# A change to a kernel

A Trainium2 kernel in raw Bass. Each change is traced through the code before it is run; then its result is given, and at the end why.

## The inputs

The reference program's inputs, by name, type and shape:

~~~text
L0_attn_x: float32 [2, 1024, 128]
L0_attn_w_down_q: float32 [64, 128]
L0_attn_w_down_kv: float32 [64, 128]
L0_attn_w_up_q: float32 [1024, 64]
L0_attn_w_up_k: float32 [1024, 64]
L0_attn_w_up_v: float32 [1024, 64]
L0_attn_w_out: float32 [128, 1024]
L0_attn_ln_scale: float32 [128]
L0_attn_ln_bias: float32 [128]
L0_ffn_gate_w: float32 [128, 8]
L0_ffn_gate_b: float32 [8]
L0_ffn_w1: float32 [8, 128, 512]
L0_ffn_b1: float32 [8, 512]
L0_ffn_w2: float32 [8, 512, 128]
L0_ffn_b2: float32 [8, 128]
L0_c: float32 [2, 128]
L0_wmod: float32 [128, 768]
~~~

## The kernel

This version passes the check below. Parts that the changes do not touch are left out, as marked.

~~~python
from contextlib import ExitStack
import numpy as np
import concourse.bass as bass
from concourse import mybir
ALU = mybir.AluOpType
ACT = mybir.ActivationFunctionType
AX = mybir.AxisListType
F32 = mybir.dt.float32
F32R = mybir.dt.float32r
I32 = mybir.dt.int32
P = 128
B, S, D = 2, 1024, 128
H, DH, LAT = 16, 64, 64
NT = B * S // P
TB = S // P
HP = H // 2
NPAIR = B * HP
HALF = 512
QUART = 256
NSTEP = 2 * TB
NGRP = NSTEP // 2
NMAX = 2 * TB
E, F = 8, 512
NSL = TB + E - 1
GS = 3
NY = 14
NG = B * NSL // GS
# ... lines 28 to 34 stand in the diff
WIDE_UNITS = [(1, 0), (0, 0), (1, 1), (0, 1)]
def ge(eng, sem, value):
    if value > 0:
        eng.wait_ge(sem, value)
def build(nc, t, out):
    ctx = ExitStack()
    with ctx:
        def sb(name, shape, dt=F32):
            return ctx.enter_context(nc.sbuf_tensor(name, shape, dt))
        def pb(name, shape=(P, HALF), dt=F32):
            return ctx.enter_context(nc.psum_tensor(name, list(shape), dt))
        def sem(name):
            return ctx.enter_context(nc.semaphore(name))
        x_sb = sb("x_sb", [P, NT, D])
        h0_row = sb("h0", [P, NT, ROW])
        h0 = h0_row[:, :, 0:D]
        hn = sb("hn", [P, NT, D])
        hT = sb("hT", [P, B * S])
        cq = sb("cq", [P, B * S], F32R)
        ck = sb("ck", [P, B * S], F32R)
        c_all = sb("c_all", [P, NT, LAT])
        ident = sb("ident", [P, P])
        ones = sb("ones", [P, 64])
        wmod_sb = sb("wmod_sb", [P, 6 * D])
        wd_sb = sb("wd_sb", [P, 2, 2 * LAT])
        c_col = sb("c_col", [P, B])
        c_e = sb("c_e", [P, 3, B])
        c_rep = sb("c_rep", [P, B, P])
        mod = sb("mod", [P, B, 6, D])
        lns = sb("lns", [P, 2])
        bst = sb("bst", [P, NT, 6])
        mv = sb("mv", [P, NT, 2])
        sd = sb("sd", [P, 2, NT])
        shift = sb("shift", [P, TB])
        big = sb("big", [P, 2 * S + FOLD + 4 * P + HALF + 6 * HALF + 2 * HALF])
        at = [0]
        def part(size):
            at[0] += size
            return big[:, at[0] - size:at[0]]
        rot = part(2 * S).rearrange("p (a n) -> p a n", a=2)
        w_first = part(FOLD)
        wu = part(4 * P).rearrange("p (w a c) -> p w a c", w=2, a=2)
        tmp = part(HALF)
        acc = part(6 * HALF).rearrange("p (b h n) -> p b h n", b=3, h=2)
        rr = part(2 * HALF).rearrange("p (a n) -> p a n", a=2)
        w2_all = big[:, 0:F * E].rearrange("p (e n) -> p e n", e=E)
        ring = big[:, F * E:F * E + 2 * GS * WROW].rearrange("p (i n) -> p i n", n=WROW)
        cos_sb, sin_sb = rot[:, 0, :], rot[:, 1, :]
        wh = sb("wh", [P, 2, 2, 2, P], F32R)
        wl = sb("wl", [P, 2, 2, 2, P], F32R)
        q_hi = sb("q_hi", [P, 3, S], F32R)
        q_lo = sb("q_lo", [P, 3, S], F32R)
        k_hi = sb("k_hi", [P, 3, S], F32R)
        k_lo = sb("k_lo", [P, 3, S], F32R)
        hi_of, lo_of = (q_hi, k_hi), (q_lo, k_lo)
        one_row = sb("one_row", [P, P], F32R)
        neg_row = sb("neg_row", [P, 2, S], F32R)
        probs = sb("probs", [P, 4, 2, HALF])
        mx = sb("mx", [P, 2, 2, TB])
        nm = sb("nm", [P, 2, 2, 4], F32R)
        den = sb("den", [P, HALF])
        denc = sb("denc", [P, 2, 2, 4])
        rc = sb("rc", [P, 2, 2, 4])
        rc_col = sb("rc_col", [P, 2, 8])
        head_row = sb("head_row", [P, 2])
        ou = sb("ou", [P, 3, HALF])
        h2T = sb("h2T", [P, S])
        xs_row = sb("xs_row", [P, 2, GS, ROW])
        moe = sb("moe", [P, 2 * GS + 2, D])
        hid_sb = sb("hid_sb", [P, 2, HALF])
        rt_sb = sb("rt_sb", [P, 12, TB * E])
        rd_dram = nc.dram_tensor("rd_dram", [2, 2, HALF], F32, kind="Internal").ap()
        xs_dram = [nc.dram_tensor(f"xs_dram{b}", [NSL * P, ROW], F32, kind="Internal").ap() for b in range(B)]
        flat = lambda a: a.rearrange("p a n -> p (a n)")
        p_flat = probs[:].rearrange("p s h n -> p (s h n)")
        wuv_sb = w_first[0:64, 0:H * LAT].rearrange("p (h l) -> p h l", h=H)
        wo_sb = p_flat[0:64, 0:H * D].rearrange("p (h d) -> p h d", h=H)
        g_tmp, g_abs = [probs[:, 2 + n, 0, :].rearrange("p (b m d) -> p b m d", b=B, m=2) for n in range(2)]
        g_raw = w_first[:, 0:HP * D]
        turn_a = [hid_sb[:, n, :] for n in range(2)] + [rr[:, 0, :], acc[:, 2, 0, :]]
        turn_b = [h2T[:, n * HALF:(n + 1) * HALF] for n in range(2)] + [rr[:, 1, :], acc[:, 2, 1, :]]
        latent_raw = [moe[:].rearrange("p a d -> p (a d)")[64:128, n * HALF:(n + 1) * HALF] for n in range(2)]
        latent_raw.append(xs_row[:].rearrange("p g t d -> p (g t d)")[64:128, 0:HALF])
        latent_raw.append(rt_sb[:].rearrange("p a d -> p (a d)")[64:128, 0:HALF])
        g_all = hT[:].rearrange("p (b j d) -> p b j d", b=B, d=D)
        h2, xw = hn, h0
        w1_sb = [ring[:, i, 0:F] for i in range(2 * GS)]
        b1_sb = [ring[:, i, F:F + F // P] for i in range(2 * GS)]
        b2_sb = [ring[:, i, F + F // P:WROW] for i in range(2 * GS)]
        ys = [moe[:, n, :] for n in range(2 * GS)]
        ys += [c_all[:].rearrange("p t d -> p (t d)")[:, n * D:(n + 1) * D] for n in range(NY - 2 * GS)]
        xT = [moe[:, 2 * GS + n, :] for n in range(2)]
        hid = [hid_sb[:, n, :] for n in range(2)]
# ... lines 128 to 134 stand in the diff
        rev = sb("rev", [P, E])
        thr = sb("thr", [P, TB])
        tix = sb("tix", [P, NSL])
        again = sb("again", [P, E * TB])
        rs = sb("rs", [P, 12, TB])
        cn = sb("cn", [P, 6, E])
        cmp3 = sb("cmp3", [P, E, NSL])
# ... lines 142 to 147 stand in the diff
        ps_o = pb("ps_o")
        ps_x = pb("ps_x")
        signals = {
            "cond_exp": "exp(-c) is there (scalar)",
            "cond_wide": "silu(c) as equal columns (vector)",
            "mod_product": "a part of the modulations is in PSUM (tensor)",
            "mod_copied": "and in SBUF (scalar)",
            "mod_scales": "1 is added to the scales (vector)",
            "gates": "the gates are kept away from zero (vector)",
            "residual": "a batch's x has its gated first block input (gpsimd)",
            "g_product": "half of the folded output weights is in PSUM (tensor)",
            "g_copied": "and in SBUF (scalar)",
            "g_gated": "one batch's, times its gate (gpsimd)",
            "var_ready": "variances of a batch's tokens, before the attention (vector)",
            "dev_ready": "their roots (scalar)",
            "inv_ready": "the inverse roots of batch 1's and its shifts (vector)",
            "norm0": "batch 0's x is normalised (vector)",
            "norm1": "batch 1's x is normalised (scalar)",
            "modulated": "a step of batch 1's modulation (gpsimd)",
            "tile_norm": "a tile's second normalisation, batch 0 (vector)",
            "tile_norm_1": "the same for batch 1 (scalar)",
            "features_T": "four tiles transposed (tensor)",
            "features": "and scaled and biased in SBUF (scalar)",
            "latent_product": "a part of the latents (tensor)",
            "latent_hi": "its upper bits (scalar)",
            "latent_lo": "its lower bits (batch 0: vector, batch 1: gpsimd)",
            "latent_copied": "batch 1: the whole of it is in SBUF (scalar)",
            "value_product": "a batch's latents with tokens on partitions (tensor)",
            "values": "and in SBUF (scalar)",
            "constants": "vector's constants",
            "tables": "gpsimd's constants",
            "pool_step": "gpsimd's steps that read each other",
            "vector_step": "vector's steps that read each other",
            "weights_split": "a step of the split of a pair's up projections (gpsimd)",
            "up_product": "a part of q or k and its swapped twin are in PSUM (tensor)",
            "turned": "a product with cos or sin (vector)",
            "rotated": "their sum: a part of the rotated q or k, in PSUM (vector)",
            "upper": "its upper bits (scalar)",
            "lower": "its lower bits; its banks are free (vector)",
            "up_copied": "pair 1: a part and its twin are in SBUF (scalar)",
            "pool_turned": "pair 1: a product with cos or sin (gpsimd)",
            "pool_rotated": "pair 1: their sum (gpsimd)",
            "pool_upper": "pair 1: its upper bits (scalar)",
            "pool_lower": "pair 1: its lower bits (gpsimd)",
            "max_product": "both heads' scores of 128 queries for the maxima (tensor)",
            "max_reduced": "their rows' maxima (vector)",
            "max_row": "both heads' maxima of half the queries, negated (vector)",
            "scores": "both heads' scores of a step, less the maximum (tensor)",
            "probs": "their probabilities (scalar)",
            "sums": "values times a step's probabilities, both heads (tensor)",
            "added": "a step is in the sums of probabilities (gpsimd)",
            "den_product": "a pair's denominators; half of the last pair's (tensor)",
            "den_read": "and read (scalar)",
            "den_columns": "half of the last pair's, queries on partitions (tensor)",
            "inverses": "denominators inverted (vector)",
            "sums_copied": "latent sums of half a pair are in SBUF (scalar)",
            "divided": "and divided (vector)",
            "out_product": "half a pair's share of the output (tensor)",
# ... lines 206 to 235 left out
        x_in = [sem(f"x_in{b}") for b in range(B)]
# ... lines 237 to 239 left out
        zeros_out, scattered = sem("zeros_out"), sem("scattered")
# ... lines 241 to 243 left out
        placed = [sem(f"placed{n}") for n in range(NY)]
        base_out = [sem(f"base_out{b}") for b in range(B)]
# ... lines 246 to 303 left out
        def _(pe):
            pe.wait_ge(s["cond_wide"], 1)
            pe.wait_ge(wmod_in, 16)
            for b in range(B):
                for n in range(2):
                    nc.tensor.matmul(ps_s[:, 2 * b + n, 0:3 * D], c_rep[:, b, :], wmod_sb[:, n * 3 * D:(n + 1) * 3 * D],
# ... lines 310 to 324 left out
            def latent(n):
                b, half, w = n // 4, n % 4 // 2, n % 2
                pe.wait_ge(s["features"], 2 * b + half + 1)
                nc.tensor.matmul(C_BANK[n], wd_sb[:, w, :], hT[:, b * S + half * HALF:b * S + (half + 1) * HALF],
# ... lines 329 to 335 left out
            def up(q, u):
# ... lines 337 to 353 left out
                src = (cq, ck)[w][:, b * S + c.start:b * S + c.stop]
# ... lines 355 to 549 left out
            def slots_T(i, k):
# ... lines 551 to 554 left out
                nc.tensor.transpose(ps_s[:, 2, 0:P], xs_row[:, g % 2, i % GS, 0:D], ident[:]).then_inc(s["slots_T"], 1)
# ... lines 556 to 568 left out
            def down_e(i, k):
                pe.wait_ge(s["hidden"], k + 1)
                ge(pe, s["y_copied"], k)
                for c in range(4):
                    ins = nc.tensor.matmul(ps_s[:, 3, 0:D], hid[i % 2][:, c * P:(c + 1) * P],
                                           w2_all[:, expert[k], c * P:(c + 1) * P], start=(c == 0), stop=(c == 3 and k >= T_DVE))
                if k < T_DVE:
                    ins = nc.tensor.matmul(ps_s[:, 3, 0:D], ones_sq[0:1, :], b2_sb[i][0:1, :], start=False, stop=True)
# ... lines 577 to 596 left out
        def _(act):
            act.wait_ge(c_in, 16)
            nc.scalar.activation(c_e[:, 0, :], c_col[:], ACT.Exp, scale=-1.0).then_inc(s["cond_exp"], 1)
            def root(n):
                act.wait_ge(s["var_ready"], n)
                ts = slice(0, TB) if n <= 2 else slice(TB, NT)
                nc.scalar.activation(sd[:, 1, ts], sd[:, 0, ts], ACT.Sqrt).then_inc(s["dev_ready"], 1)
            root(1)
            for n in range(4):
                act.wait_ge(s["mod_product"], n + 1)
                dst = mod[:, n // 2, 3 * (n % 2):3 * (n % 2) + 3, :].rearrange("p a d -> p (a d)")
                nc.scalar.copy(dst, ps_s[:, n, 0:3 * D]).then_inc(s["mod_copied"], 1)
            def normalised(dst, src, n):
                act.wait_ge(s["inv_ready"], n + 1)
                for k in range(TB, NT):
# ... lines 612 to 627 left out
            def latent_upper(n):
                half, w = divmod(n % 4, 2)
                c = (n // 4) * S + half * HALF
# ... lines 631 to 709 left out
            for p in range(NPAIR):
                for g in range(NGRP):
                    if p > 0 and g == (2 if p == LAST else 1):
                        den_out(p - 1, ps_s[:, 2, :])
                    if g == 5 and p == LAST:
                        den_out(p, ps_m[:, 0, :])
                    if g == 0 and 2 <= p + 1 <= LAST:
                        upper(p + 1, NGRP - 1)
                    if g > 0 and p + 2 <= LAST:
                        upper(p + 2, g - 1)
                    expo(p, 2 * g)
                    expo(p, 2 * g + 1)
                    if g == 0 and p > 0:
                        o_out(p - 1, 1)
                    if g == 4:
                        o_out(p, 0)
                    if p == HP + 2 and g in (3, 4, 5, 6):
                        h2_rows(range(2 * g - 6, 2 * g - 4))
                    if p == LAST - 1 and g in (1, 2):
                        h2T_out(0, g - 1)
                    if p == LAST and g == 0:
                        exp_logits(0)
            den_out(LAST, ps_m[:, 1, :], 1)
            o_out(LAST, 1)
            def hidden(i, k):
                act.wait_ge(s["hidden_product"], k + 1)
                ge(act, s["y_product"], k - 1)
                for c in range(4):
                    ins = nc.scalar.activation(hid[i % 2][:, c * P:(c + 1) * P], ps_s[:, i % 2, c * P:(c + 1) * P], ACT.Relu,
                                               bias=b1_sb[i][:, c:c + 1])
                ins.then_inc(s["hidden"], 1)
            def slots_out(i, k):
                act.wait_ge(s["slots_T"], k + 1)
                ge(act, s["hidden_product"], k - 1)
                nc.scalar.copy(xT[i % 2], ps_s[:, 2, 0:P]).then_inc(s["slots_in"], 1)
            def y_out(i, k):
                act.wait_ge(s["y_product"], k + 1)
                nc.scalar.copy(ys[k % NY], ps_s[:, 3, 0:D]).then_inc(s["y_copied"], 1)
            slots_out(0, 0)
            for k in range(NA * GS):
                if k + 1 < NA * GS:
                    slots_out((k + 1) % (2 * GS), k + 1)
                hidden(k % (2 * GS), k)
                if 0 < k <= T_DVE:
                    y_out((k - 1) % (2 * GS), k - 1)
                if k in T_FEAT:
                    h2T_out(1, T_FEAT.index(k))
                if k == T_LOG:
                    exp_logits(1)
            for k in range(NA * GS, NG * GS):
                hidden(k % (2 * GS), k)
        @block.gpsimd
        def _(pool):
            V = nc.gpsimd
            V.memset(ident[:], 0.0).then_inc(s["pool_step"], 1)
            pool.wait_ge(s["pool_step"], 1)
            V.affine_select(out=ident[:], in_=ident[:], compare_op=ALU.not_equal, fill=1.0, base=0,
                            pattern=[[-1, P]], channel_multiplier=1).then_inc(s["tables"], 1)
            V.memset(ones_sq[:], 1.0)
# ... lines 769 to 775 stand in the diff
            V.affine_select(out=tri[:], in_=ones_sq[:], compare_op=ALU.is_gt, fill=0.0, base=0,
                            pattern=[[1, P]], channel_multiplier=-1)
            V.iota(rev[:], [[-1, E]], base=E, channel_multiplier=0, allow_small_or_imprecise_dtypes=True)
            V.iota(thr[:], [[P, TB]], base=0, channel_multiplier=0, allow_small_or_imprecise_dtypes=True)
            V.iota(tix[:], [[1, NSL]], base=0, channel_multiplier=0,
                   allow_small_or_imprecise_dtypes=True).then_inc(s["tables"], 1)
            def split(q):
                pool.wait_ge(up_in, 16 * (q + 1))
                if q >= 2:
                    pool.wait_ge(s["up_product"], n_up(q - 2, 3 if q < 4 else 7))
                tiles = lambda a: a.rearrange("p w a c -> p (w a) c")
                hi, lo, whole = tiles(wh[:, q % 2, :, :, :]), tiles(wl[:, q % 2, :, :, :]), tiles(wu[:])
                one = ones_sq[:].unsqueeze(1).to_broadcast([P, 4, P])
                V.tensor_tensor(hi, whole, one, ALU.mult).then_inc(s["weights_split"], 1)
                pool.wait_ge(s["weights_split"], 2 * q + 1)
                V.tensor_tensor(lo, whole, hi.bitcast(F32), ALU.subtract).then_inc(s["weights_split"], 1)
            pool.wait_ge(s["norm0"], 1)
            split(0)
            def wide(b, m):
                return mod[:, b, m:m + 1, :].to_broadcast([P, TB, D])
            def gated(b):
                pool.wait_ge(s["g_copied"], 2)
                pool.wait_ge(s["value_product"], b + 1)
                V.tensor_tensor(g_all[:, b, :, :], g_raw.rearrange("p (j d) -> p j d", d=D),
                                mod[:, b, 2:3, :].to_broadcast([P, HP, D]), ALU.mult).then_inc(s["g_gated"], 1)
            def residual(b, step):
                tb = slice(b * TB, (b + 1) * TB)
                if step == 0:
                    pool.wait_ge(s["tile_norm_1" if b else "tile_norm"], TB)
                    V.tensor_tensor(h0[:, tb, :], h0[:, tb, :], wide(b, 2), ALU.mult).then_inc(s["residual"], 1)
                else:
                    pool.wait_ge(s["residual"], 2 * b + 1)
                    V.tensor_tensor(x_sb[:, tb, :], x_sb[:, tb, :], h0[:, tb, :], ALU.add).then_inc(s["residual"], 1)
            def modulate(step):
                hb = h0[:, TB:NT, :]
                if step == 0:
                    pool.wait_ge(s["norm1"], 1)
                    pool.wait_ge(s["mod_scales"], 1)
                else:
                    pool.wait_ge(s["modulated"], 1)
                V.tensor_tensor(hb, hb, wide(1, 1 - step), (ALU.mult, ALU.add)[step]).then_inc(s["modulated"], 1)
            pool.wait_ge(s["tile_norm"], TB)
            split(1)
            modulate(0)
            modulate(1)
            def latent_lower(n):
                half, w = divmod(n % 4, 2)
                c = slice((n // 4) * S + half * HALF, (n // 4) * S + (half + 1) * HALF)
                dst = (cq, ck)[w][64:128, c]
                pool.wait_ge(s["latent_copied"], n - 3)
                V.tensor_tensor(dst, latent_raw[n - 4], dst.bitcast(F32), ALU.subtract).then_inc(s["latent_lo"], 1)
            def turn_1(u):
                w, c = unit_columns(1, u)
                a, b = turn_a[u], turn_b[u]
                if u == 0:
                    pool.wait_ge(rot_in, 32)
                pool.wait_ge(s["up_copied"], u + 1)
                V.tensor_tensor(a, a, cos_sb[:, c], ALU.mult).then_inc(s["pool_turned"], 1)
                V.tensor_tensor(b, b, sin_sb[:, c], ALU.mult).then_inc(s["pool_turned"], 1)
                pool.wait_ge(s["pool_turned"], 2 * u + 2)
                V.tensor_tensor(a, a, b, ALU.add).then_inc(s["pool_rotated"], 1)
            def lower_1(u):
                w, c = unit_columns(1, u)
                pool.wait_ge(s["pool_upper"], u + 1)
                V.tensor_tensor(lo_of[w][:, 1, c], turn_a[u], hi_of[w][:, 1, c].bitcast(F32),
                                ALU.subtract).then_inc(s["pool_lower"], 1)
            turn_1(0)
            for u in range(1, 4):
                turn_1(u)
                lower_1(u - 1)
            split(2)
            lower_1(3)
            pool.wait_ge(s["gates"], 1)
            gated(0)
            def add(p, st):
                half, kt = divmod(st, TB)
                pool.wait_ge(s["probs"], n_step(p, st))
                if kt == 1:
                    first = probs[:, (st - 1) % 4, :, :]
                    ge(pool, s["den_product"], n_den(p + half - 2))
                else:
                    first = acc[:, buf(p, half), :, :]
                    pool.wait_ge(s["added"], n_add(p, st) - 1)
                V.tensor_tensor(acc[:, buf(p, half), :, :], first, probs[:, st % 4, :, :], ALU.add).then_inc(s["added"], 1)
            def inverse_root_0():
                v = sd[:, 0, 0:TB]
                step = s["inv2_step"]
                pool.wait_ge(s["var2_ready"], 1)
                V.tensor_scalar_add(v, mv[:, 0:TB, 1], EPS).then_inc(step, 1)
                pool.wait_ge(step, 1)
                V.tensor_tensor(v, v, half_neg[:], ALU.pow).then_inc(step, 1)
                pool.wait_ge(step, 2)
                V.tensor_tensor(shift[:], mv[:, 0:TB, 0], v, ALU.mult).then_inc(step, 1)
                pool.wait_ge(step, 3)
                V.tensor_tensor(shift[:], zero[:, 0:TB], shift[:], ALU.subtract).then_inc(s["inv2_ready"], 1)
            def modulate_2(step):
                hb = h2[:, 0:TB, :]
                if step == 0:
                    pool.wait_ge(s["norm2_rows"], 4)
                else:
                    pool.wait_ge(s["norm2_scaled"], 1)
                V.tensor_tensor(hb, hb, wide(0, 4 - step), (ALU.mult, ALU.add)[step]).then_inc(s[("norm2_scaled", "norm2")[step]], 1)
            def inverse_root(half):
                v = sd[:, 0, TB + 4 * half:TB + 4 * half + 4]
# ... lines 880 to 886 stand in the diff
                    nc.gpsimd.indirect_dma_start(out=xs_dram[b], out_offset=bass.IndirectOffsetOnAxis(ap=slot[:, k:k + 1], axis=0),
                                                 in_=h0_row[:, k, :], in_offset=None).then_inc(scattered, 16)
            for p in range(LAST):
                for st in range(NSTEP):
                    if st % TB:
                        add(p, st)
                    if st == 0 and p == HP + 2:
                        inverse_root_0()
                    if st == 0 and p in (HP + 3, HP + 4):
                        modulate_2(p - HP - 3)
                    if st == TB and p + 3 <= LAST:
                        split(p + 3)
                    if st == 0 and 1 <= p <= 4:
                        pool.wait_ge(s["added"], n_add(p - 1, NSTEP - 1))
                        latent_lower(p + 3)
                        pool.wait_ge(s["latent_lo"], p + 4)
                    if st == 0 and p < 4:
                        residual(p // 2, p % 2)
                    if st == 0 and p == 4:
                        gated(1)
            def token_ids(g):
                pool.wait_ge(group_in[g % 2], 16 * (g // 2 + 1))
                V.tensor_copy(token[:, GS * g:GS * g + GS],
                              xs_row[:, g % 2, :, D].bitcast(I32)).then_inc(s["token_ids"], 1)
            def place(k):
                if k < NA * GS:
                    pool.wait_ge(s["token_ids"], k // GS + 1)
                else:
                    pool.wait_ge(s["token_ids_1"], k // GS - NA + 1)
                if k < T_DVE:
                    pool.wait_ge(s["y_scaled"], k + 1)
# ... lines 918 to 924 stand in the diff
                V.tensor_tensor(ys[k], ys[k], mod[:, 0, 5, :], ALU.mult).then_inc(s["y_scaled"], 1)
            scatter(0)
            inverse_root(0)
            token_ids(0)
            token_ids(1)
            inverse_root(1)
            pool.wait_ge(base_out[0], 16)
            for k in range(NG * GS):
                if k == T_SCAT:
                    scatter(1)
                    token_ids(4)
                if k == NA * GS:
                    pool.wait_ge(base_out[1], 16)
                if k < T_DVE:
                    scale(k)
                place(k)
                if k in (1, 4):
                    token_ids(k // GS + 2)
        @block.vector
        def _(dve):
            seq = [0]
            V = nc.vector
            def then(ins):
                seq[0] += 1
                ins.then_inc(s["vector_step"], 1)
                dve.wait_ge(s["vector_step"], seq[0])
            V.memset(ones[:], 1.0)
            V.memset(one_row[:].bitcast(F32), 0.0)
            then(V.memset(neg_row[:].bitcast(F32), 0.0))
            V.memset(one_row[0:1, :].bitcast(F32), 1.0)
            V.memset(one_row[64:65, :].bitcast(F32), 1.0).then_inc(s["constants"], 1)
            then(V.memset(head_row[:], 0.0))
            for n in range(4):
                V.memset(head_row[32 * n:32 * n + 1, n // 2:n // 2 + 1], 1.0)
            def statistics(src, tiles):
                for k in tiles:
                    ins = V.bn_stats(bst[:, k, :], src[:, k, :])
                then(ins)
                for k in tiles:
                    ins = V.bn_aggr(mv[:, k, :], bst[:, k, :])
                then(ins)
                ts = slice(tiles[0], tiles[-1] + 1)
                V.tensor_scalar_add(sd[:, 0, ts], mv[:, ts, 1], EPS).then_inc(s["var_ready"], 1)
            def inverse(tiles, n):
                ts = slice(tiles[0], tiles[-1] + 1)
                dve.wait_ge(s["dev_ready"], n)
                then(V.reciprocal(sd[:, 0, ts], sd[:, 1, ts]))
                if n >= 3:
                    V.scalar_tensor_tensor(out=shift[:], in0=mv[:, ts, 0], scalar=-1.0, in1=sd[:, 0, ts],
                                           op0=ALU.mult, op1=ALU.mult).then_inc(s["inv_ready"], 1)
            def normalise(dst, src, tiles):
                for k in tiles:
                    ins = V.tensor_scalar(dst[:, k, :], src[:, k, :], mv[:, k, 0:1], sd[:, 0, k:k + 1],
                                          ALU.subtract, ALU.mult)
                    if dst is hn:
                        ins.then_inc(s["tile_norm"], 1)
                return ins
            T0, T1 = range(0, TB), range(TB, NT)
            dve.wait_ge(s["cond_exp"], 1)
# ... lines 984 to 987 left out
            for b in range(B):
                ins = V.tensor_copy(c_rep[:, b, :], c_e[:, 0, b:b + 1].to_broadcast([P, P]))
# ... lines 990 to 997 left out
            mod_now = lambda m: ps_s[:, 0:1, m * D:(m + 1) * D].to_broadcast([P, TB, D])
# ... lines 999 to 1005 left out
            def latent_lower(n):
                half, w = divmod(n % 4, 2)
                c = slice((n // 4) * S + half * HALF, (n // 4) * S + (half + 1) * HALF)
# ... lines 1009 to 1073 left out
            def out_add(p, half, bank):
# ... lines 1075 to 1079 left out
                V.tensor_tensor(xt, xt, bank.rearrange("p (t d) -> p t d", d=D), ALU.add).then_inc(s["out_added"], 1)
# ... lines 1081 to 1109 left out
            def block_out(half):
                tiles = T1[4 * half:4 * half + 4]
                ts = slice(tiles[0], tiles[-1] + 1)
                wide = lambda m: mod[:, 1, m:m + 1, :].to_broadcast([P, 4, D])
# ... lines 1114 to 1121 left out
            tok = lambda a: a.unsqueeze(2).to_broadcast([P, TB, E])
            row = lambda a: a.unsqueeze(1).to_broadcast([P, TB, E])
# ... lines 1124 to 1134 left out
            def choose(b):
# ... lines 1136 to 1161 left out
                then(V.tensor_tensor(by_exp(one_hot), rev[:].unsqueeze(2).to_broadcast([P, E, TB]),
                                     rs[:, 11, :].unsqueeze(1).to_broadcast([P, E, TB]), ALU.is_equal))
# ... lines 1164 to 1169 left out
            def find_slots(b):
# ... lines 1171 to 1173 left out
                then(V.tensor_tensor(cmp3[:, :, 0:TB], cn[:, 1, :].unsqueeze(2).to_broadcast([P, E, TB]),
                                     thr[:].unsqueeze(1).to_broadcast([P, E, TB]), ALU.is_gt))
# ... lines 1176 to 1180 left out
                then(V.tensor_tensor(by_exp(at), by_exp(count), cn[:, 5, :].unsqueeze(2).to_broadcast([P, E, TB]), ALU.add))
# ... lines 1182 to 1184 left out
                then(V.tensor_tensor(cmp3[:], cn[:, 3, :].unsqueeze(2).to_broadcast([P, E, NSL]),
                                     tix[:].unsqueeze(1).to_broadcast([P, E, NSL]), ALU.is_le))
                then(V.reduce_sum(tcount[:], cmp3[:].rearrange("p e t -> p t e"), AX.X))
                V.tensor_scalar(eid[:, b * NSL:(b + 1) * NSL], tcount[:], float(E - 1), None, ALU.min).then_inc(s["slots"], 1)
# ... lines 1189 to 1242 left out
                dve.wait_ge(s["hidden_product"], k - 1)
                V.tensor_copy(xT[i % 2], ps_s[:, 2, 0:P]).then_inc(s["slots_in"], 1)
            def y_out(i, k):
                dve.wait_ge(s["y_product"], k + 1)
                ge(dve, placed[k % NY], 16 * (k // NY))
                y = ys[k % NY]
                V.tensor_tensor(y, ps_s[:, 3, 0:D], b2_sb[i], ALU.add).then_inc(s["y_copied"], 1)
                dve.wait_ge(s["y_copied"], k + 1)
                V.tensor_tensor(y, y, mod[:, k // (NA * GS), 5, :], ALU.mult).then_inc(s["y_scaled_1"], 1)
            def token_ids(g):
                dve.wait_ge(group_in[g % 2], 16 * (g // 2 + 1))
                V.tensor_copy(token[:, GS * g:GS * g + GS],
                              xs_row[:, g % 2, :, D].bitcast(I32)).then_inc(s["token_ids_1"], 1)
            for k in range(T_DVE, NA * GS):
                y_out(k % (2 * GS), k)
            slots_out(GS, NA * GS)
            for k in range(NA * GS, NG * GS):
                if k < NG * GS - 1:
                    slots_out((k + 1) % (2 * GS), k + 1)
                if k % GS == 0:
                    token_ids(k // GS)
                if k > NA * GS:
                    y_out((k - 1) % (2 * GS), k - 1)
            y_out(2 * GS - 1, NG * GS - 1)
        @block.sync
        def _(sp):
            def weights(q):
                ge(sp, s["weights_split"], 2 * q)
                sp.dma_start(wu[:], t["wqk"][q % HP]).then_inc(up_in, 16)
            def max_rows(q, half):
                sp.wait_ge(s["max_row"], 2 * q + half + 1)
                if q >= 2:
                    sp.wait_ge(s["scores"], n_step(q - 2, TB * half + TB - 1))
                for h in range(2):
                    for n in range(4):
                        row = neg_row[64 * h:64 * h + 1, q % 2, half * HALF + n * P:half * HALF + (n + 1) * P]
                        sp.dma_start(row.bitcast(F32), nm[:, half, h, n:n + 1].bitcast(F32)).then_inc(row_placed[half], 16)
            def den_cols(p, halves):
                sp.wait_ge(s["den_read"], n_den(p))
                ge(sp, s["inverses"], p)
                for half in halves:
                    for h in range(2):
                        j = 32 * (2 * half + h)
                        sp.dma_start(denc[:, half, h, :], den[j:j + 1, :]).then_inc(den_cols_in, 16)
            def inv_rows(p, halves):
                sp.wait_ge(s["inverses"], p + 1)
                some = slice(halves[0], halves[-1] + 1)
                sp.dma_start(rd_dram[some].rearrange("a h (p f) -> p (a h) f", f=4),
                             rc[:, some, :, :].rearrange("p a h f -> p (a h) f")).then_inc(inv_out, 16)
            def inv_spread(p, halves):
                sp.wait_ge(inv_out, 16 * (p + 1))
                for half in halves:
                    for h in range(2):
                        sp.dma_start(rr[64 * h:64 * h + 64, half, :],
                                     rd_dram[half, h:h + 1, :].to_broadcast([64, HALF])).then_inc(inv_in, 16)
            def base(b):
                sp.wait_ge(s["out_added"], n_part(HP * (b + 1) - 1, 1))
                sp.dma_start(out[b * S:(b + 1) * S, :].rearrange("(t p) d -> p t d", p=P),
                             x_sb[:, b * TB:(b + 1) * TB, :]).then_inc(base_out[b], 16)
# ... lines 1302 to 1307 stand in the diff
            sp.dma_start(c_col[:], t["c_t"]).then_inc(c_in, 16)
            tokens(0)
            tokens(1)
            sp.dma_start(wmod_sb[:], t["wmod"]).then_inc(wmod_in, 16)
            weights(0)
            sp.dma_start(lns[:], t["lns"]).then_inc(lns_in, 16)
            sp.dma_start(wd_sb[:], t["wd"]).then_inc(down_in, 16)
            tokens(2)
            tokens(3)
            sp.dma_start(cos_sb, t["cos"]).then_inc(rot_in, 16)
            sp.dma_start(sin_sb, t["sin"]).then_inc(rot_in, 16)
            sp.dma_start(wuv_sb, t["wuv"]).then_inc(vo_in, 16)
            sp.dma_start(wo_sb, t["wo"]).then_inc(vo_in, 16)
            weights(1)
            sp.dma_start(gw_sb[:], t["gate_w"]).then_inc(gatew_in, 16)
# ... lines 1323 to 1330 stand in the diff
            max_rows(0, 1)
            weights(3)
            for p in range(NPAIR):
                if p > 0:
                    max_rows(p, 1)
                    if p == LAST:
                        sp.wait_ge(s["rotated"], all_units(LAST))
                        sp.wait_ge(s["weights_split"], 2 * NPAIR)
                        sp.wait_ge(s["g_gated"], B)
                        expert_weights(0, E)
                    den_cols(p - 1, (0, 1))
                    inv_rows(p - 1, (0, 1))
                    inv_spread(p - 1, (0, 1))
                if p < LAST:
# ... lines 1345 to 1350 stand in the diff
                k = g * GS + i
                ge(sp, s["y_copied"], k - 2 * GS + 1)
                e = sp.value_load(eid[0:1, k:k + 1], min_val=0, max_val=E - 1)
                sp.dma_start(ring[:, par * GS + i, :], t["experts"][e]).then_inc(expert_in[par * GS + i], 16)
            def slots_in(g, par):
                b, n = divmod(g, NA)
                ge(sp, s["slots_T"], GS * (g - 1))
                if g < NA + 2:
                    ge(sp, s["token_ids"], g - 1)
                else:
                    sp.wait_ge(s["token_ids_1"], g - 1 - NA)
                sp.wait_ge(scattered, 16 * TB * (b + 1))
                rows = xs_dram[b][n * (GS * P):(n + 1) * (GS * P), :].rearrange("(t p) d -> p t d", p=P)
                sp.dma_start(xs_row[:, par, :, :], rows).then_inc(group_in[par], 16)
            def group(g, par):
                expert_data(g, par, 0)
                slots_in(g, par)
                expert_data(g, par, 1)
                expert_data(g, par, 2)
                if g == 1:
                    base(1)
            sp.wait_ge(s["divided"], n_part(LAST - 1, 1))
            sp.wait_ge(s["slots"], 2)
            for g in range(NG):
                if g == NA:
                    sp.wait_ge(s["slots"], 4)
                group(g, g % 2)
            for n in range(NY):
                sp.wait_ge(placed[n], 16 * ((NG * GS - 1 - n) // NY + 1))
            for b in range(B):
                sp.wait_ge(base_out[b], 16)
def tables():
    inv_freq = 1.0 / 10000.0 ** (np.arange(0, DH, 2, dtype=np.float32) / DH)
    freqs = np.outer(np.arange(S, dtype=np.float32), inv_freq)
    cos = np.concatenate([np.cos(freqs), np.cos(freqs)], -1)[:, ::2].T
    sin = np.concatenate([np.sin(freqs), np.sin(freqs)], -1)[:, ::2].T
    return (np.ascontiguousarray(np.concatenate([cos] * 4), dtype=np.float32),
            np.ascontiguousarray(np.concatenate([-sin, sin] * 2), dtype=np.float32))
def layout(i):
    def up(w):
        w = np.asarray(w).reshape(HP, 2, DH // 2, 2, LAT).transpose(0, 4, 1, 3, 2)
        w = np.stack([w, w[:, :, :, ::-1]], 2).reshape(HP, LAT, 2, P)
        return np.concatenate([w, w], 1)
    cos, sin = tables()
    f = lambda a: np.ascontiguousarray(np.asarray(a))
    return {
        "x": f(i["L0_attn_x"]).reshape(B * S, D),
        "c_t": f(np.asarray(i["L0_c"]).T),
        "wmod": f(i["L0_wmod"]),
        "wd": f(np.stack([np.concatenate([np.asarray(w)] * 2) for w in (i["L0_attn_w_down_q"], i["L0_attn_w_down_kv"])]
                         ).transpose(2, 0, 1)),
        "lns": f(np.stack([np.asarray(i["L0_attn_ln_scale"]), np.asarray(i["L0_attn_ln_bias"])], 1)),
        "wqk": f(np.stack([up(i["L0_attn_w_up_q"]), up(i["L0_attn_w_up_k"])], 2)),
        "cos": cos, "sin": sin,
        "wuv": f(np.asarray(i["L0_attn_w_up_v"]).reshape(H, DH, LAT).transpose(1, 0, 2)),
        "wo": f(np.asarray(i["L0_attn_w_out"]).T.reshape(H, DH, D).transpose(1, 0, 2)),
        "gate_w": f(i["L0_ffn_gate_w"]), "gate_b": f(i["L0_ffn_gate_b"]).reshape(1, E),
        "expert_w2": f(np.asarray(i["L0_ffn_w2"]).reshape(E, 4, P, D).transpose(0, 2, 1, 3).reshape(E, P, 4 * D)),
        "experts": f(np.concatenate([np.asarray(i["L0_ffn_w1"]),
                                     np.asarray(i["L0_ffn_b1"]).reshape(E, 4, P).transpose(0, 2, 1),
                                     np.broadcast_to(np.asarray(i["L0_ffn_b2"])[:, None, :], (E, P, D))], 2)),
    }
def kernel(**inputs):
    import concourse.bacc as bacc
    from concourse.bass_utils import run_bass_kernel_spmd
    nc = bacc.Bacc("TRN2", target_bir_lowering=False, num_devices=1)
# ... lines 1417 to 1423 stand in the diff
~~~

## The check

Each version is built for the chip and then run in the instruction-level simulator with its race detector on. The run must end, and the outputs must be finite and agree with the reference within bounds. A version can fail by a data race, a semaphore race, a deadlock, NaN or inf, wrong values, a read of memory that it has not written, or a refusal by the build. The simulator fills memory that was never written with NaN and refuses most reads of bytes that still belong to an earlier tile. The race detector takes semaphore waits and drains, with what follows from them, as order. Queue order serves between TensorE's matmuls and transposes, except in the row-tile case below; on another engine it does not order a compute instruction's write after an earlier compute instruction's read, whatever the distance. It also counts as data races, when nothing orders them, two engines on one PSUM bank and 32-partition quadrant, reads included; two matmuls from different row tiles of one tiling mode into one bank and quadrant; and two Pool instructions in which different Q7 cores both read or both write the same 16 partitions, the cores being counted from each operand's start partition. A wait on an engine's compute instruction covers its earlier compute instructions. Most reads of SBUF or PSUM bytes last written under another tensor's name are refused, padding included.

## Change 1, to the kernel above

~~~diff
--- before.py
+++ after.py
@@ -28,7 +28,7 @@
 NA = NG // B
 FOLD = H // 2 * D + F // P + D
 WROW = F + F // P + D
-ROW = D + 4
+ROW = D + 2
 EPS = 1e-5
 SCALE = 0.125
 UNITS = [(1, 0), (1, 1), (0, 0), (1, 2), (1, 3), (0, 1), (0, 2), (0, 3)]
@@ -128,7 +128,7 @@
         rt = [rt_sb[:], wmod_sb[:].rearrange("p (a n) -> p a n", a=12)]
         gw_sb = sb("gw_sb", [P, E])
         gb_sb = sb("gb_sb", [P, E])
-        zero = sb("zero", [P, ROW])
+        zero = sb("zero", [P, D])
         tri = sb("tri", [P, P])
         ones_sq = sb("ones_sq", [P, P])
         half_neg = sb("half_neg", [P, TB])
@@ -142,6 +142,7 @@
         tcount = sb("tcount", [P, NSL])
         slot = sb("slot", [P, NT], I32)
         token = sb("token", [P, B * NSL], I32)
+        spare = sb("spare", [P, NSL, ROW - D], I32)
         eid = sb("eid", [P, B * NSL], I32)
         ps_s = pb("ps_s", (P, 4, HALF))
         ps_m = pb("ps_m", (P, 2, HALF))
@@ -769,7 +770,7 @@
             V.memset(half_neg[:], -0.5)
             V.memset(again[:], 1.0).then_inc(s["pool_step"], 1)
             V.memset(zero[:, 0:D], 0.0)
-            V.memset(zero[:, D:ROW].bitcast(I32), 1 << 20).then_inc(s["pool_step"], 1)
+            V.iota(spare[:], [[P, NSL], [0, ROW - D]], base=NT * P, channel_multiplier=1).then_inc(s["pool_step"], 1)
             V.iota(h0_row[:, :, D:ROW].bitcast(I32), [[P, NT], [0, ROW - D]], base=0, channel_multiplier=1)
             pool.wait_ge(s["pool_step"], 3)
             V.memset(again[:].rearrange("p (e t) -> p e t", e=E)[:, :, 0:1], 0.0)
@@ -880,7 +881,7 @@
                 pool.wait_ge(s["var2_ready"], half + 2)
                 V.tensor_tensor(v, v, half_neg[:, 0:4], ALU.pow).then_inc(s["inv2_ready"], 1)
             def scatter(b):
-                pool.wait_ge(zeros_out, 16 * B)
+                pool.wait_ge(zeros_out, 16 * (B + B * NSL))
                 pool.wait_ge(s["slots"], 2 * b + 1)
                 pool.wait_ge(s["weighted"], b + 1)
                 for k in range(b * TB, (b + 1) * TB):
@@ -918,7 +919,7 @@
                 else:
                     pool.wait_ge(s["y_scaled_1"], k - T_DVE + 1)
                 nc.gpsimd.indirect_dma_start(out=out, out_offset=bass.IndirectOffsetOnAxis(ap=token[:, k:k + 1], axis=0),
-                                             in_=ys[k % NY], in_offset=None, bounds_check=NT * P - 1, oob_is_err=False,
+                                             in_=ys[k % NY], in_offset=None,
                                              compute_op=ALU.add).then_inc(placed[k % NY], 16)
             def scale(k):
                 pool.wait_ge(s["y_copied"], k + 1)
@@ -1302,6 +1303,9 @@
             def expert_weights(e0, e1):
                 for e in range(e0, e1):
                     sp.dma_start(w2_all[:, e, :], t["expert_w2"][e]).then_inc(weights_in, 16)
+            def spare_rows(n):
+                for b in range(B):
+                    sp.dma_start(xs_dram[b][n * P:(n + 1) * P, D:ROW].bitcast(I32), spare[:, n, :]).then_inc(zeros_out, 16)
             def tokens(g):
                 sp.dma_start(x_sb[:, 4 * g:4 * g + 4, :],
                              t["x"][4 * g * P:4 * (g + 1) * P, :].rearrange("(t p) d -> p t d", p=P)).then_inc(x_in[g // 2], 16)
@@ -1323,8 +1327,8 @@
             sp.dma_start(gb_sb[:], t["gate_b"].to_broadcast([P, E])).then_inc(gatew_in, 16)
             sp.wait_ge(s["tables"], 2)
             for b in range(B):
-                sp.dma_start(xs_dram[b].rearrange("(t p) d -> p t d", p=P),
-                             zero[:].unsqueeze(1).to_broadcast([P, NSL, ROW])).then_inc(zeros_out, 16)
+                sp.dma_start(xs_dram[b][:, 0:D].rearrange("(t p) d -> p t d", p=P),
+                             zero[:].unsqueeze(1).to_broadcast([P, NSL, D])).then_inc(zeros_out, 16)
             weights(2)
             sp.wait_ge(s["constants"], 1)
             max_rows(0, 0)
@@ -1345,6 +1349,9 @@
                     max_rows(p + 1, 0)
                 if p + 4 <= LAST:
                     weights(p + 4)
+                if 1 <= p <= NSL // 2 + 1:
+                    for n in range(2 * p - 2, min(2 * p, NSL)):
+                        spare_rows(n)
                 if p == HP + 1:
                     base(0)
             def expert_data(g, par, i):
@@ -1417,7 +1424,7 @@
     arrays = layout(inputs)
     aps = {n: nc.dram_tensor(f"in_{n}", a.shape, mybir.dt.from_np(a.dtype), kind="ExternalInput").ap()
            for n, a in arrays.items()}
-    out = nc.dram_tensor("out_dram", [B * S, D], F32, kind="ExternalOutput").ap()
+    out = nc.dram_tensor("out_dram", [B * S + NSL * P, D], F32, kind="ExternalOutput").ap()
     build(nc, aps, out)
     r = run_bass_kernel_spmd(nc, [{f"in_{n}": a for n, a in arrays.items()}], core_ids=[0])
-    return r.results[0]["out_dram"].reshape(B, S, D)
+    return r.results[0]["out_dram"][:B * S].reshape(B, S, D)
~~~

### Trace

1. The hunks in order.
 - `ROW` goes from 132 to 130. This touches `h0_row`, `xs_row` and `xs_dram`.
 - `zero` shrinks from `[P, ROW]` to `[P, D]`.
 - A new SBUF tensor `spare`, `[128, 15, 2]` I32, is added (NSL = 8+8-1 = 15).
 - The memset of the id columns of `zero` becomes an iota into `spare`, which carries the same `pool_step` increment.
 - The `scatter` wait goes from 32 to 16*(2+30) = 512 on `zeros_out`.
 - `place` loses `bounds_check` and `oob_is_err`.
 - A helper `spare_rows(n)` issues two DMAs.
 - The zeroing DMAs cover columns 0:D only.
 - `spare_rows` is called at p = 1..8.
 - `out_dram` grows from 2048 to 3968 rows, and the return value is sliced to 2048.

2. Is anything broken by ROW = 130? `xs_row` flattened has 2*3*130 = 780 columns, so `latent_raw`'s `[64:128, 0:HALF]` still fits. `h0` is `h0_row[:, :, 0:D]`, unaffected. Column D starts at byte 512 of a 520-byte row, so it is element-aligned. `token_ids` reads column D alone. Space: `spare` adds 120 bytes per partition, while `h0_row` loses 128, `xs_row` 48 and `zero` 16, so the total does not grow.

3. Is every use of `zero` still in range? The printed ones are `V.memset(zero[:, 0:D], 0.0)`, `zero[:, 0:TB]` in `inverse_root_0` and the zeroing DMA's `zero[:].unsqueeze(1).to_broadcast([P, NSL, D])`. All fit 128 columns. Uses in omitted lines cannot be checked.

4. Is `spare` written before SP reads it, and does `pool_step` still count? The `pool_step` increments are the memset of `ident` (1), the memset of `again` (2) and the new iota (3), and `pool.wait_ge(s["pool_step"], 3)` follows. SP executes `sp.wait_ge(s["tables"], 2)` before the pair loop, and the second `tables` increment is on the `tix` iota, later on Pool than the `spare` iota. By the check's rule that wait covers earlier Pool instructions, so the read is ordered. The iota's form, a [128, 15, 2] output with a zero-step last pattern, matches the neighbouring one into `h0_row`. It is SBUF only, so legal for GpSimd.

5. Which values does it hold? 2048 + 128*n + p. First: n=0, p=0 gives 2048. Middle: n=7, p=5 gives 2949. Last: n=14, p=127 gives 2048+1792+127 = 3967. `out` has 2048+15*128 = 3968 rows, so all are inside without a bounds check. Real ids come from the `h0_row` iota: 128*k + p, 0 to 2047.

6. Does the wait of 512 get met? At p=1, n = 0,1; at p=4, n = 6,7; at p=7, n = 12,13; at p=8, `min(16, 15)` leaves n = 14. That is 15 values of n, two DMAs each: 30. With the two zeroing DMAs that makes 32*16 = 512. `scatter(0)` stands after Pool's loop over `range(LAST)`, with LAST = 15 in a 16-pair kernel. The last spare DMA is issued in SP's p=8 iteration, which does not depend on a scatter. Nothing waits on `zeros_out` at an intermediate value in the printed lines. The Trainium skill's DMA page warns that two DMAs sharing one semaphore make partial counts meaningless; only the full 512 is waited for here, so that is met.

7. Do the spare DMAs race with the zeroing ones? They write columns 128:130 and the zeroing writes 0:128 of the same rows: disjoint bytes. `scatter` writes whole 130-element rows only after 512, so after all 32. SP's reads in `slots_in` wait for `scattered`. The source and destination of a spare DMA are both I32 `[128, 2]`, so no cast on SP's queue. Closed.

8. Both batches get the same spare ids: can two accumulates meet on one row? Slot tile n of batch 0 is k = n, that of batch 1 is k' = n+15, and both may add into row 2048+128n+p. The DMA page warns that accumulates on the same bytes lose updates unless one waits for the other's semaphore. For n=0, k'=15: `place(15)` waits for `y_scaled_1` >= 15-T_DVE+1, incremented by Vector after `y_out(15)`. Before that Vector ran `y_out(14)`, with `ge(dve, placed[k % NY], 16 * (k // NY))`, that is `placed[0]` >= 16, the completion of `place(0)`. T_DVE cannot exceed 14, because `scale(k)` indexes `ys[k]` in a list of 14, so `y_out(14)` is indeed Vector's. For n=7: `y_out(21)` waits `placed[7]` >= 16, before `place(22)`. For n=14: `y_out(28)` waits `placed[0]` >= 32, so `place(14)`, before `place(29)`. Ordered by semaphores throughout.

9. Are indices unique within one DMA? Within a tile the spare ids differ by p and real ids are one per token. The DMA page's rule on repeated indices is met.

10. What do the accumulates at rows 2048 and up add to? `place` uses `compute_op=ALU.add`, and the DMA page states that an accumulate reads its destination and writes it later. Before, an empty slot held 1 << 20 and was dropped by the bounds check, so the only rows read were those that `base(b)` had written: `out[b * S:(b + 1) * S, :]`, waited for through `base_out`. Now an empty slot names a row from 2048 to 3967. Who writes those first? `base(0)` covers 0:1024 and `base(1)` covers 1024:2048. No printed instruction writes beyond 2048 other than the accumulate itself.

11. Do such slots always exist? Each batch has 15*128 = 1920 slots for 1024 tokens, one `h0_row` row scattered per token, so 896 slots stay empty per batch whatever the routing. Tiles are all processed (`range(NG * GS)`, 30). So accumulates into never-written rows happen on every input.

12. Does the slicing `[:B * S]` save it? The returned array is free of the spare rows, so they cannot make it wrong. Yet the check fills never-written memory with NaN and also fails a version for NaN on the way or for reading unwritten memory. If the output buffer starts at zero, the spare rows stay finite and the version passes; how the harness prepares an output tensor is not printed. Under the stated fill, NaN + y is NaN in the first `place` with an empty slot.

13. Weighing. Ids, counts, ordering and space close. The exposed point is the read half of the accumulate into rows 2048 and up of `out_dram`, which no instruction initialises. By the stated fill, NaN appears there, first at an early `place` whose tile has empty slots. The alternatives are a pass, if outputs are pre-zeroed or DMA results are not inspected, or a report worded as an unwritten read. The forecast leans to NaN, with real doubt.

Verdict before the run: it produces NaN or inf (chance of passing: 45 in 100).

### Result

The version passed the check. It also gave the right result on a Trainium2 chip.

## Why change 1 passed

A near version failed with a data race:

~~~text
RaceCondition: Single-core race (core 0)
READ(out_dram) without proper synchronization with prior op WRITE(out_dram) that updates placed0 to 16, but this READ only waited on placed0 >= 0. Both are SDMA packets (numbered per (queue, engine) ring, over the whole run, in the order their producers registered them): prior is packet #8 on SWDGE queue 0 (qPoolDynamic) engine 2; current is packet #9 on SWDGE queue 0 (qPoolDynamic) engine 2: same ring (engine 2), but no packet from #8 up to (not including) #9 carries DMB, and a bit on the later packet itself orders nothing before it. Remedy: DMB on the earlier packet (or one between them) if  [cut]
[cut]
~~~

From that version to this one (the hunks that bear on the fault; 3 others are left out):

~~~diff
--- before.py
+++ after.py
@@ -143,4 +143,5 @@
         slot = sb("slot", [P, NT], I32)
         token = sb("token", [P, B * NSL], I32)
+        spare = sb("spare", [P, NSL, ROW - D], I32)
         eid = sb("eid", [P, B * NSL], I32)
         ps_s = pb("ps_s", (P, 4, HALF))
@@ -770,5 +771,5 @@
             V.memset(again[:], 1.0).then_inc(s["pool_step"], 1)
             V.memset(zero[:, 0:D], 0.0)
-            V.iota(zero[:, D:ROW].bitcast(I32), [[0, ROW - D]], base=NT * P, channel_multiplier=1).then_inc(s["pool_step"], 1)
+            V.iota(spare[:], [[P, NSL], [0, ROW - D]], base=NT * P, channel_multiplier=1).then_inc(s["pool_step"], 1)
             V.iota(h0_row[:, :, D:ROW].bitcast(I32), [[P, NT], [0, ROW - D]], base=0, channel_multiplier=1)
             pool.wait_ge(s["pool_step"], 3)
@@ -881,5 +882,5 @@
                 V.tensor_tensor(v, v, half_neg[:, 0:4], ALU.pow).then_inc(s["inv2_ready"], 1)
             def scatter(b):
-                pool.wait_ge(zeros_out, 16 * B)
+                pool.wait_ge(zeros_out, 16 * (B + B * NSL))
                 pool.wait_ge(s["slots"], 2 * b + 1)
                 pool.wait_ge(s["weighted"], b + 1)
@@ -1303,4 +1304,7 @@
                 for e in range(e0, e1):
                     sp.dma_start(w2_all[:, e, :], t["expert_w2"][e]).then_inc(weights_in, 16)
+            def spare_rows(n):
+                for b in range(B):
+                    sp.dma_start(xs_dram[b][n * P:(n + 1) * P, D:ROW].bitcast(I32), spare[:, n, :]).then_inc(zeros_out, 16)
             def tokens(g):
                 sp.dma_start(x_sb[:, 4 * g:4 * g + 4, :],
@@ -1346,4 +1350,7 @@
                 if p + 4 <= LAST:
                     weights(p + 4)
+                if 1 <= p <= NSL // 2 + 1:
+                    for n in range(2 * p - 2, min(2 * p, NSL)):
+                        spare_rows(n)
                 if p == HP + 1:
                     base(0)
@@ -1418,5 +1425,5 @@
     aps = {n: nc.dram_tensor(f"in_{n}", a.shape, mybir.dt.from_np(a.dtype), kind="ExternalInput").ap()
            for n, a in arrays.items()}
-    out = nc.dram_tensor("out_dram", [B * S + P, D], F32, kind="ExternalOutput").ap()
+    out = nc.dram_tensor("out_dram", [B * S + NSL * P, D], F32, kind="ExternalOutput").ap()
     build(nc, aps, out)
     r = run_bass_kernel_spmd(nc, [{f"in_{n}": a for n, a in arrays.items()}], core_ids=[0])
~~~

The place most likely to break was two accumulating DMAs meeting on one spare row of `out_dram`. The DMA skill page says an accumulate reads its destination and writes it later, and that an earlier DMA's semaphore must be waited for.

In the near version every empty slot of partition p held 2048 + p, from `[[0, ROW - D]]`, and the output had only P extra rows. Two `place` DMAs of consecutive tiles could then add into the same row. The message fits: a READ of `out_dram` against a prior WRITE that updates `placed0`, waited on only to 0. The prior is `place(0)`, the first to bring `placed[0]` to 16. The later packet is on Pool's queue, where only `place` touches `out_dram`, so it belongs to a following `place`; the message does not say which.

Here `V.iota(spare[:], [[P, NSL], [0, ROW - D]], base=NT * P, channel_multiplier=1)` gives slot tile n the ids 2048 + 128n + p, up to 3967, and `out` has 3968 rows. Within a batch no spare row repeats. Across batches tile n meets tile n+15, and `ge(dve, placed[k % NY], 16 * (k // NY))` in `y_out(n + 14)` has waited for `place(n)` first; `place(n + 15)` follows a later `y_scaled_1`.

The spare ids are complete before the scatter: 2 + 30 DMAs give 512 on `zeros_out`. The added rows are sliced off, and the run raised no NaN or unwritten read from them.

The trace in hindsight. Steps 12 and 13 went wrong. Step 10 quoted `compute_op=ALU.add` and found no other printed write to the rows from 2048 up, which is true, and so is step 11's count of empty slots. Step 12 then applied the check's sentence on never-written memory to `out_dram`, an `ExternalOutput`, although it admitted that the output's preparation is not printed; step 13 leaned to NaN on that. The pass shows that these accumulates raised nothing; how the buffer starts is not shown.

What the printed code did show: the spare rows feed nothing, since `[:B * S]` drops them and no instruction reads them except the accumulates. The addition of exactly `NSL * P` rows, matched to distinct ids, pointed to sharing as the risk, and the ids of step 5 with the waits of step 8 had closed that.

Step 8's waits hold: `placed[0]` at 16 before `place(15)`, `placed[7]` at 16 before `place(22)`, `placed[0]` at 32 before `place(29)`. It treated the cross-batch case and left the within-batch case to the ids of step 5, without saying that this was where a shared row would race. The counts of 512, 3967 and 3968 recount correctly.

To carry over. When dropped out-of-bounds indices of an accumulating DMA become real spare rows, check that no two such DMAs in flight name the same row, tile by tile and across batches, and find the completion wait for each pair that does.
